# A change to a kernel

A Trainium2 kernel in Tile for eight cores. Each change is traced through the code before it is run; then its result is given, and at the end why.

## The inputs

From the reference program:

~~~python
kernel_name = 'mk_seq_postln_d2_jaxref_r8_374d21'
~~~

The reference program's inputs, by name, type and shape, before any split over the cores:

~~~text
L0_attn_x: bfloat16 [32, 256, 128]
L0_attn_W_qkv: bfloat16 [384, 128]
L0_attn_b_qkv: bfloat16 [384]
L0_attn_W_out: bfloat16 [128, 128]
L0_attn_b_out: bfloat16 [128]
L0_ffn_gate_w: bfloat16 [8, 128]
L0_ffn_w1: bfloat16 [8, 128, 128]
L0_ffn_b1: bfloat16 [8, 128]
L0_ffn_w2: bfloat16 [8, 128, 128]
L0_ffn_b2: bfloat16 [8, 128]
L0_ffn_w3: bfloat16 [8, 128, 128]
L0_ffn_b3: bfloat16 [8, 128]
L0_ffn_sw1: bfloat16 [128, 128]
L0_ffn_sb1: bfloat16 [128]
L0_ffn_sw2: bfloat16 [128, 128]
L0_ffn_sb2: bfloat16 [128]
L0_ffn_sw3: bfloat16 [128, 128]
L0_ffn_sb3: bfloat16 [128]
L1_attn_w_qkv: bfloat16 [128, 384]
L1_attn_b_qkv: bfloat16 [384]
L1_attn_w_out: bfloat16 [128, 128]
L1_attn_b_out: bfloat16 [128]
L1_attn_w_gate: bfloat16 [128, 128]
L1_attn_b_gate: bfloat16 [128]
L1_attn_pos_bias: bfloat16 [44, 16]
L1_ffn_gate_w: bfloat16 [8, 128]
L1_ffn_expert_w: bfloat16 [8, 128, 128]
~~~

## The kernel

This version passes the check below. Parts that the changes do not touch are left out, as marked.

~~~python
import numpy as np
import ml_dtypes
import concourse.bass as bass
import concourse.tile as tile
from concourse import mybir
F32 = mybir.dt.float32
BF = mybir.dt.bfloat16
OP = mybir.AluOpType
ACTF = mybir.ActivationFunctionType
AX = mybir.AxisListType
EPS = 1e-5
SLOTS = [4, 3, 2, 1, 0, 8, 6, 16, 12, 32, 24, 64, 48, 128, 96, 192]
PAD = 192
SHIFT, LIM, LOW, TB = (8.0, 20.0), (88.0, 100.0), (24.0, 50.0), 40.0
def input_shard_spec():
    return {"L0_attn_x": (("core_a", "core_b", "hbm"), None, None)}
def _bf(a):
    return np.asarray(a, np.float32).astype(ml_dtypes.bfloat16)
def _host_consts():
    h = np.arange(16)
    slopes = 2.0 ** (-h / 2.0)
    i = np.arange(128)
    T = np.exp(-slopes[None, :, None] * np.abs(i[:, None, None] - i[None, None, :]))
    T[:, 0:2] *= np.exp(TB)
    ident = np.eye(128)
    bones = np.zeros((128, 16))
    bones[np.arange(128), np.arange(128) // 8] = 1.0
    sel = np.zeros((128, 8, 128))
# ... lines 29 to 33 left out
    augq = np.zeros((4, 32, 256))
    augq[:, 8:12] = pat
    augq[:, 12:16] = pat
    augk = np.zeros((4, 4, 32, 256))
    r8 = np.sqrt(8.0)
    for g in range(4):
        for j in range(4):
            s = slopes[4 * g + j] * r8
            w = min(4 * g + j, 2) // 2
            cd, tb = r8 * (SHIFT[w] + (TB if w == 0 else 0.0)), r8 * SHIFT[w]
            v = np.stack([np.where(lo, -s, 0), np.where(lo, -tb - s * (128 - n), -cd), np.where(hi, -s, 0), np.where(hi, -tb - s * (n - 128), -cd)])
            vh = _bf(v).astype(np.float64)
            vl = v - vh
            augk[g, j, 8:12] = vh
            augk[g, j, 12:16] = vl
    rows = np.zeros((4, 8, 2, 4, 2, 256))
    rows[:, :, 0] = augq[:, None, 8:16, None, None].transpose(0, 2, 1, 3, 4, 5).reshape(4, 8, 1, 1, 256)
    rows[:, :, 1] = augk[:, :, 8:16].transpose(1, 2, 0, 3)[:, :, :, None]
    augq = augq.reshape(128, 256)
    augk = augk.transpose(1, 2, 0, 3)[:, :, 0:2].reshape(128, 512)
    c = np.concatenate([ident, bones, sel.reshape(128, 1024), augq, augk], axis=1)
    return _bf(c), _bf(T.reshape(128, 2048)), np.eye(128, dtype=np.float32), _bf(rows.reshape(32, 4096)), np.concatenate([np.abs(i[:, None, None] + np.array([0, 128])[None, :, None] - n[None, None, :]).astype(np.float32).reshape(128, 512), np.tile(-slopes * np.sqrt(8.0), (128, 1)).astype(np.float32)], axis=1)
C_ID, C_BO, C_SEL, C_AQ, C_AK, C_END = 0, 128, 144, 1168, 1424, 1936
def kernel(tc, ins, outs):
    nc = tc.nc
    out = outs[0]
    hc, hT, hI, hR, hD = _host_consts()
    d_c = nc.inline_tensor(hc, name="kc_consts")
    d_T = nc.inline_tensor(hT, name="kc_alibi")
    d_I = nc.inline_tensor(hI, name="kc_ident")
    d_D = nc.inline_tensor(hD, name="kc_dist")
    d_R = nc.inline_tensor(hR, name="kc_rows")
    V, S, P, G = nc.vector, nc.scalar, nc.tensor, nc.gpsimd
    from contextlib import ExitStack
    st = ExitStack()
    with st:
        cp = st.enter_context(tc.sbuf_pool(name="const", bufs=1))
        wp = st.enter_context(tc.sbuf_pool(name="work", bufs=2))
        ps = st.enter_context(tc.psum_pool(name="ps", bufs=1))
        dp = st.enter_context(tc.tile_pool(name="dr", bufs=1, space=bass.MemoryType.DRAM))
        def in_order(i):
            tc.stamp_issue_order_token(i.ins, "act_table")
        BUFS = {"ma": 1, "mb": 1, "s2": 2, "o": 2}
        def bank(tag, shape, dt=F32):
            return ps.tile(shape, dt, tag=tag, bufs=BUFS[tag], name=tag)
        stA = cp.tile([128, 128], BF, name="stA")
        stB = cp.tile([128, 128], BF, name="stB")
        wqe = cp.tile([128, 2, 2, 4, 32], BF, name="wqe")
        stE = cp.tile([128, 128], BF, name="stE")
        V.memset(stE[:], 0.0)
        V.memset(stA[:], 0.0)
        G.memset(wqe[:], 0.0)
        V.memset(stB[:], 0.0)
        x_sb = cp.tile([128, 8, 128], BF, name="x_sb")
        xv = ins["L0_attn_x"].rearrange("b (t p) c -> p (b t) c", p=128)
        cc_t = cp.tile([128, C_END], BF, name="cc_t")
        wq_sb = cp.tile([128, 3, 128], BF, name="wq_sb")
        bqkv = ins["L0_attn_b_qkv"]
        b1qkv = ins["L1_attn_b_qkv"]
        LD = nc.sync.dma_start
        sp_order = tc.manual_schedule(engines={mybir.EngineType.SP, mybir.EngineType.Pool, mybir.EngineType.PE, mybir.EngineType.DVE})
        sp_order.__enter__()
        LD(out=wq_sb[:], in_=ins["L0_attn_W_qkv"].rearrange("(k p) i -> p k i", p=128))
        S.dma_start(out=cc_t[:, 0:C_SEL], in_=d_c[:, 0:C_SEL])
        LD(out=x_sb[:, 0:4, :], in_=xv[:, 0:4, :])
        LD(out=stE[4:12, :].rearrange("g (j r) -> g j r", j=4)[:, :, 0:8], in_=bqkv[0:256].rearrange("(g j d) -> g j d", g=8, j=4))
        LD(out=stE[2:4, :], in_=bqkv[0:256].rearrange("(k c) -> k c", k=2))
        LD(out=stE[0:1, :], in_=ins["L0_attn_b_out"][:].unsqueeze(0))
        LD(out=stE[1:2, :], in_=bqkv[256:384].unsqueeze(0))
        S.dma_start(out=cc_t[:, C_AQ:C_END], in_=d_c[:, C_AQ:C_END])
        LD(out=cc_t[:, C_SEL:C_AQ], in_=d_c[:, C_SEL:C_AQ])
        T_sb = cp.tile([128, 16, 128], BF, name="T_sb")
        LD(out=T_sb[:, 0:4], in_=d_T[:, 0:512].rearrange("p (h n) -> p h n", h=4))
        q_A = wp.tile([128, 2, 2, 2, 256], BF, tag="xsq0", bufs=1, name="q_A")
        q_B = wp.tile([128, 2, 2, 2, 256], BF, tag="xsq1", bufs=1, name="q_B")
        q_C = cp.tile([128, 2, 4, 2, 256], BF, name="q_C")
        dR = d_R.rearrange("(j r) (k g m) -> j r k g m", j=4, k=2, g=4)
        LD(out=x_sb[:, 4:8, :], in_=xv[:, 4:8, :])
        for j in range(4):
            LD(out=q_B[32 * j + 8:32 * j + 16].rearrange("p k g b n -> p k g (b n)"), in_=dR[j][:, :, 2:4])
        LD(out=T_sb[:, 4:16], in_=d_T[:, 512:2048].rearrange("p (h n) -> p h n", h=12))
        idf = cp.tile([128, 128], F32, name="idf")
        w1_sb = cp.tile([128, 9, 128], BF, name="w1_sb")
        w3_sb = cp.tile([128, 9, 128], BF, name="w3_sb")
        w2_sb = cp.tile([128, 9, 128], BF, name="w2_sb")
        b2a = cp.tile([128, 128], BF, name="b2a")
        pbb = cp.tile([128, 44, 16], BF, name="pbb")
        wqkv1 = cp.tile([128, 384], BF, name="wqkv1")
        wg1 = cp.tile([128, 128], BF, name="wg1")
        wo1 = cp.tile([128, 128], BF, name="wo1")
        ew_sb = cp.tile([128, 8, 128], BF, name="ew_sb")
        vpad = dp.tile([4, PAD + 256, 128], BF, name="vpad")
        cdr = dp.tile([4, 8, 256], BF, name="cdr")
        zt = cp.tile([96, 256], BF, name="zt")
        wo_sb = cp.tile([128, 128], BF, name="wo_sb")
        mhalf = cp.tile([128, 4], F32, name="mhalf")
        def mid_loads():
            LD(out=wo_sb[:], in_=ins["L0_attn_W_out"][:, :])
            LD(out=pbb[:].rearrange("p a h -> p (a h)"), in_=ins["L1_attn_pos_bias"].rearrange("a h -> (a h)").partition_broadcast(128))
            for j in range(4):
                LD(out=q_C[32 * j + 8:32 * j + 16].rearrange("p k g b n -> p k g (b n)"), in_=dR[j])
        def late_loads():
            LD(out=stA[2:3, :], in_=ins["L1_attn_b_out"][:].unsqueeze(0))
            LD(out=stA[3:4, :].rearrange("o (d h) -> o d h", d=8), in_=b1qkv[256:384].rearrange("(h d) -> d h", h=16).unsqueeze(0), allow_slow_non_contiguous=True)
            for nm, r, k in [("L0_ffn_b1", 0, 8), ("L0_ffn_sb1", 8, 1), ("L0_ffn_b3", 9, 8), ("L0_ffn_sb3", 17, 1), ("L0_ffn_gate_w", 18, 8), ("L1_ffn_gate_w", 26, 8)]:
                LD(out=stB[r:r + k, :], in_=ins[nm][:].unsqueeze(0) if k == 1 else ins[nm][:, :])
            LD(out=stB[34:36, :], in_=b1qkv[0:256].rearrange("(k c) -> k c", k=2))
            LD(out=stB[36:37, :].rearrange("o (d h) -> o d h", d=8), in_=ins["L1_attn_b_gate"][:].rearrange("(h d) -> d h", h=16).unsqueeze(0), allow_slow_non_contiguous=True)
            G.memset(mhalf[:], -0.5)
            LD(out=idf[:], in_=d_I[:, :])
            G.memset(b2a[:], 0.0)
            for t, a, b in ((w1_sb, "L0_ffn_w1", "L0_ffn_sw1"), (w3_sb, "L0_ffn_w3", "L0_ffn_sw3"), (w2_sb, "L0_ffn_w2", "L0_ffn_sw2")):
                LD(out=t[:, 8, :], in_=ins[b][:, :])
                LD(out=t[:, 0:8, :], in_=ins[a].rearrange("e d i -> d e i"))
            LD(out=b2a[0:8, :], in_=ins["L0_ffn_b2"][:, :])
            LD(out=b2a[8:9, :], in_=ins["L0_ffn_sb2"][:].unsqueeze(0))
            LD(out=wqkv1[:], in_=ins["L1_attn_w_qkv"][:, :])
            LD(out=wg1[:], in_=ins["L1_attn_w_gate"][:, :])
            wov = ins["L1_attn_w_out"].rearrange("(h d) o -> d h o", h=16)
            for d in range(8):
                LD(out=wo1[16 * d:16 * d + 16, :], in_=wov[d])
            LD(out=ew_sb[:], in_=ins["L1_ffn_expert_w"].rearrange("e d c -> d e c"))
            G.memset(zt[:], 0.0)
            for b in range(4):
                LD(out=vpad[b, 0:PAD, :].rearrange("(p r) c -> p (r c)", p=96), in_=zt[:])
        ident = cc_t[:, C_ID:C_ID + 128]
        bones = cc_t[:, C_BO:C_BO + 16]
        augq = cc_t[:, C_AQ:C_AQ + 256]
        augk = cc_t[:, C_AK:C_AK + 512].rearrange("p (g n) -> p g n", g=2)
        sel = cc_t[:, C_SEL:C_SEL + 1024].rearrange("p (e m) -> p e m", e=8)
        pw = bank("ma", [128, 3, 128], BF)
        for k in range(3):
            P.transpose(pw[:, k, :], wq_sb[:, k, :], ident)
        for k in range(2):
            V.tensor_copy(out=wqe[:, k, :, :, 0:8], in_=pw[:, k, 0:64].rearrange("p (g j d) -> p g j d", g=2, j=4))
        wqT = cp.tile([128, 3, 128], BF, name="wqT")
        S.copy(wqT[:], pw[:])
        wvT = wqT[:, 2, :]
        xT = cp.tile([128, 1024], BF, name="xT")
        def load_xT(hf):
            px = bank("ma" if hf else "mb", [128, 4, 128], BF)
            for t in range(4):
                P.transpose(px[:, t, :], x_sb[:, 4 * hf + t, :], ident)
            yield
            V.tensor_copy(out=xT[:, hf * 512:(hf + 1) * 512], in_=px[:].rearrange("p t c -> p (t c)"))
        for _ in load_xT(0):
            pass
        pst = bank("o", [128, 128], BF)
        P.transpose(pst[:], stE[:], ident)
        colA = cp.tile([128, 16], F32, name="colA")
        S.copy(colA[:], pst[:, 0:16])
        def bias_mm(dst, row, start, stop=False, lo=0, hi=128):
            P.matmul(dst, lhsT=sel[:, row, :], rhs=(stE if row < 2 else stA)[:, lo:hi], start=start, stop=stop, skip_group_check=True)
        colB = cp.tile([128, 40], F32, name="colB")
        gTb = cp.tile([128, 8], BF, name="gTb")
        bgh = cp.tile([128, 1], F32, name="bgh")
        woT = cp.tile([128, 128], BF, name="woT")
        def woT_prep():
            p3 = bank("mb", [128, 128], BF)
            P.transpose(p3[:], wo_sb[:], ident)
            yield
            V.tensor_copy(out=woT[:], in_=p3[:])
        def late_prep():
            p2 = bank("mb", [128, 128], BF)
            P.transpose(p2[:], stB[:], ident)
            yield
            V.tensor_copy(out=colB[:], in_=p2[:, 0:40])
            V.tensor_copy(out=gTb[:], in_=p2[:, 18:26])
            V.tensor_scalar(out=bgh[:], in0=colB[:, 36:37], scalar1=0.5, scalar2=None, op0=OP.mult)
        va = cp.tile([128, 8, 16, 9], BF, name="va")
        G.memset(va[:, :, :, 8:9], 1.0)
        def proj_v(hf):
            t = 4 * hf
            pv = bank("ma", [128, 4, 128])
            for u in range(4):
                if u == 2:
                    yield
                P.matmul(pv[:, u, :], lhsT=xT[:, (t + u) * 128:(t + u + 1) * 128], rhs=wvT, start=True, stop=False, skip_group_check=True)
                bias_mm(pv[:, u, :], 1, False, True)
            yield
            V.tensor_copy(out=va[:, t:t + 4, :, 0:8], in_=pv[:].rearrange("p t (h d) -> p t h d", h=16))
        def proj_qk(g, ks=(0, 1)):
            for k in ks:
                pq = bank("mb" if k else "ma", [128, 512])
                P.matmul(pq[:], lhsT=wqe[:, k, g, :, :].rearrange("p j r -> p (j r)"), rhs=xT[:, 0:512], start=True, stop=True)
                aug = augq if k == 0 else augk[:, g, :]
                V.scalar_tensor_tensor(
                    out=q_A[:, k, g], in0=pq[:].rearrange("p (b n) -> p b n", b=2),
                    scalar=colA[:, 4 + 4 * k + g:5 + 4 * k + g], in1=aug.unsqueeze(1).to_broadcast([128, 2, 256]),
                    op0=OP.add, op1=OP.add)
        qk_dr = dp.tile([2, 128, 2, 2, 256], BF, name="qk_dr")
        SQ = []
        DK = [None, None]
        def dense_qk(hf, ks=(0, 1)):
            if 0 in ks:
                DK[hf] = wp.tile([128, 2, 512], BF, tag="dk", bufs=1, name="dk")
            dk = DK[hf]
            for k in ks:
                pq = bank("ma" if hf else "o", [128, 512])[:]
                P.matmul(pq, lhsT=wqT[:, k, :], rhs=xT[:, hf * 512:(hf + 1) * 512], start=True, stop=True)
                if hf == 0:
                    S.activation(out=dk[:, k, :], in_=pq, func=ACTF.Identity, bias=colA[:, 2 + k:3 + k])
                else:
                    yield
                    V.tensor_scalar(out=dk[:, k, :], in0=pq, scalar1=colA[:, 2 + k:3 + k], scalar2=None, op0=OP.add)
            LD(out=qk_dr[hf].rearrange("c k i n -> c k (i n)"), in_=dk[:])
            if hf == 0:
                SQ.append(wp.tile([128, 2, 3, 512], BF, tag="cB", bufs=2, name="sq"))
            G.tensor_tensor(out=SQ[0][:, hf, 0:2], in0=dk[:], in1=dk[:], op=OP.mult)
            G.tensor_tensor(out=SQ[0][:, hf, 2], in0=dk[:, 0], in1=dk[:, 1], op=OP.mult)
            src = qk_dr[hf].rearrange("(g j d) k i n -> j d k g (i n)", g=4, j=4)
            for j in range(4):
                if hf == 0:
                    LD(out=q_B[32 * j:32 * j + 8].rearrange("p k g b n -> p k g (b n)"), in_=src[j][:, :, 2:4])
                else:
                    LD(out=q_C[32 * j:32 * j + 8].rearrange("p k g b n -> p k g (b n)"), in_=src[j])
        def qk(k, g, b, r):
            return q_C[r, k, g, b - 2] if b >= 2 else (q_A[r, k, g, b] if g < 2 else q_B[r, k, g - 2, b])
        flag = cp.tile([1, 1], mybir.dt.int32, name="flag")
        mask = cp.tile([128, 1], mybir.dt.int32, name="mask")
        ones16 = cp.tile([16, 128], BF, name="ones16")
        G.memset(ones16[:], 1.0)
        lims = cp.tile([16, 2], F32, name="lims")
        nbones = cp.tile([128, 16], BF, name="nbones")
        G.tensor_scalar(out=nbones[:], in0=bones, scalar1=-1.0, scalar2=None, op0=OP.mult)
        for sl_, w in ((slice(0, 16), 1), (slice(0, 2), 0)):
            G.memset(lims[sl_, 0:1], 8.0 * LIM[w] ** 2)
            G.memset(lims[sl_, 1:2], 8.0 ** 0.5 * LOW[w])
        at_all = cp.tile([128, 4, 2, 128], BF, name="at_all")
        G.memset(at_all[:], 0.0)
        def bound():
            sq = SQ[0]
            n2 = bank("mb", [128, 8, 3, 16])
            for u in range(8):
                for k in range(3):
                    P.matmul(n2[:, u, k, :], lhsT=sq[:, u // 4, k, (u % 4) * 128:(u % 4) * 128 + 128], rhs=nbones[:] if k == 2 else bones, start=True, stop=True)
            yield
            m2 = wp.tile([128, 3, 16], BF, tag="m2", bufs=1, name="m2")
            V.tensor_reduce(out=m2[:], in_=n2[:].rearrange("p u k h -> p k h u"), axis=AX.X, op=OP.max)
            yield
            pt = bank("mb", [16, 3, 128], BF)
            for k in range(3):
                P.transpose(pt[:, k, :], m2[:, k, :], ident)
            yield
            mm = wp.tile([16, 3], F32, tag="mm", bufs=1, name="mm")
            V.tensor_reduce(out=mm[:], in_=pt[:], axis=AX.X, op=OP.max)
            ok = wp.tile([16, 1], BF, tag="ok", bufs=1, name="ok")
            V.tensor_scalar(out=ok[:], in0=mm[:, 0:1], scalar1=mm[:, 1:2], scalar2=lims[:, 0:1], op0=OP.mult, op1=OP.is_le)
            V.scalar_tensor_tensor(out=ok[:], in0=mm[:, 2:3], scalar=lims[:, 1:2], in1=ok[:], op0=OP.is_le, op1=OP.mult)
            yield
            pc = bank("mb", [128, 1])
            P.matmul(pc[:], lhsT=ones16[:], rhs=ok[:], start=True, stop=True)
            yield
            V.tensor_scalar(out=flag[:], in0=pc[0:1, :], scalar1=15.5, scalar2=None, op0=OP.is_le)
            V.tensor_scalar(out=mask[:], in0=pc[:], scalar1=15.5, scalar2=None, op0=OP.is_ge)
            yield
        def slow_attn():
            r8 = float(8 ** 0.5)
            unsafe = nc.values_load(flag[0:1, 0:1], min_val=0, max_val=1)
            with tc.If(unsafe != 0):
                qkx = wp.tile([8, 2, 16, 256], BF, tag="prod", bufs=1, name="qkx")
                fb = wp.tile([128, 2048], F32, tag="cB", bufs=2, name="fb")
                hb = wp.tile([128, 2048], BF, tag="vs", bufs=6, name="hb")
                dist = fb[:, 0:512].rearrange("p (t m) -> p t m", t=2)
                LD(out=fb[:, 0:528], in_=d_D[:, :])
                with tc.For_i(0, 2, 1) as fh:
                    with tc.For_i(0, 2, 1) as fi:
                        for k in range(2):
                            LD(out=qkx[:, k].unsqueeze(2), in_=qk_dr[bass.ds(fh, 1), :, k, bass.ds(fi, 1), :].rearrange("a (h d) i n -> d h (a i) n", h=16))
                        vv = hb[:, 1024:1280].rearrange("p (t h d) -> p t h d", t=2, h=16)
                        V.tensor_copy(out=vv, in_=va[:, bass.ds(fh * 4 + fi * 2, 2), :, 0:8])
                        with tc.For_i(0, 8, 1) as hp:
                            for nb in range(2):
                                s = bank("ma", [128, 2, 256])
                                z = fb[:, 528:1040].rearrange("p (j m) -> p j m", j=2)
                                sml = fb[:, 1040:1046]
                                for j in range(2):
                                    P.matmul(s[:, j, :], lhsT=qkx[:, 0, bass.ds(hp * 2 + j, 1), nb * 128:nb * 128 + 128].rearrange("d a n -> d (a n)"), rhs=qkx[:, 1, bass.ds(hp * 2 + j, 1), :].rearrange("d a n -> d (a n)"), start=True, stop=True)
                                for j in range(2):
                                    V.scalar_tensor_tensor(out=z[:, j, :], in0=dist[:, nb, :], scalar=fb[:, bass.ds(hp * 2 + (512 + j), 1)], in1=s[:, j, :], op0=OP.mult, op1=OP.add)
                                V.tensor_reduce(out=sml[:, 0:2], in_=z, axis=AX.X, op=OP.max)
                                V.tensor_scalar(out=sml[:, 2:4], in0=sml[:, 0:2], scalar1=-1.0 / r8, scalar2=None, op0=OP.mult)
                                p = hb[:, 0:512].rearrange("p (j m) -> p j m", j=2)
                                for j in range(2):
                                    in_order(S.activation(out=p[:, j, :], in_=z[:, j, :], func=ACTF.Exp, scale=1.0 / r8, bias=sml[:, 2 + j:3 + j], accum_out=sml[:, 4 + j:5 + j]))
                                pt = bank("mb", [128, 2, 2, 128], BF)
                                for j in range(2):
                                    for mb in range(2):
                                        P.transpose(pt[:, j, mb, :], p[:, j, mb * 128:mb * 128 + 128], ident)
                                pT = hb[:, 512:1024].rearrange("p (j t n) -> p j t n", j=2, t=2)
                                V.tensor_copy(out=pT, in_=pt[:])
# ... lines 325 to 331 left out
        x1 = cp.tile([128, 8, 128], F32, name="x1")
        def layer_norm(z, dst, nt, eng, sfx=""):
            stt = wp.tile([128, nt, 6], F32, tag="bnst" + sfx, bufs=1, name="bnst")
            mv = wp.tile([128, nt, 2], F32, tag="bnmv" + sfx, bufs=1, name="bnmv")
            rs = wp.tile([128, nt], F32, tag="rs" + sfx, bufs=1, name="rs")
# ... lines 337 to 343 left out
            if "S" in eng:
                nm = wp.tile([128, nt], F32, tag="nm" + sfx, bufs=1, name="nm")
                V.scalar_tensor_tensor(out=nm[:], in0=mv[:, :, 0], scalar=-1.0, in1=rs[:], op0=OP.mult, op1=OP.mult)
            for t in range(nt):
                if eng[t % len(eng)] == "V":
                    V.tensor_scalar(out=dst[:, t, :], in0=z[:, t, :], scalar1=mv[:, t, 0:1], scalar2=rs[:, t:t + 1], op0=OP.subtract, op1=OP.mult)
                else:
                    S.activation(out=dst[:, t, :], in_=z[:, t, :], func=ACTF.Identity, scale=rs[:, t:t + 1], bias=nm[:, t:t + 1])
            yield
        seqg = [(0, 0), (1, 0), (0, 1), (1, 1), (0, 2), (0, 3), (1, 2), (1, 3)] + [(b, g) for b in (2, 3) for g in range(4)]
        pairs = [(b, g, pr) for b, g in seqg for pr in range(2)]
        sq, o_seq = {}, {}
        def scores(n):
            if n >= len(pairs):
                return
            b, g, pr = pairs[n]
            s = sq[n] = bank("s2", [128, 2, 2, 256])
            for mb in range(2):
                for jj in range(2):
                    j = 2 * pr + jj
                    r = slice(32 * j, 32 * j + 16)
                    P.matmul(s[:, jj, mb, :], lhsT=qk(1, g, b, r)[:, mb * 128:mb * 128 + 128], rhs=qk(0, g, b, r), start=True, stop=True, tile_position=(32 * j, 0))
        def values(b, h, o, p):
            for jj in range(2):
                for nb in range(2):
                    for mb in range(2):
                        P.matmul(o[:, nb, h + jj, :], lhsT=p[:, jj, mb, nb * 128:nb * 128 + 128], rhs=va[:, 2 * b + mb, h + jj, :], start=(mb == 0), stop=(mb == 1))
        def attn0_run(hook):
            for n, (b, g, pr) in enumerate(pairs):
                if b not in o_seq:
                    o_seq[b] = bank("o", [128, 2, 16, 9])
                o, s = o_seq[b], sq.pop(n)
                p = wp.tile([128, 2, 2, 256], BF, tag="p", bufs=4, name="p")
                in_order(S.activation(out=p[:], in_=s[:], func=ACTF.Exp, scale=float(8 ** -0.5)))
                h = 4 * g + 2 * pr
                diag = bass.AP(tensor=p[:].tensor, offset=p[:].offset, ap=[p[:].ap[0], [512, 2], [384, 2], [1, 128]])
                V.tensor_tensor(out=diag, in0=diag, in1=T_sb[:, h:h + 2, :].unsqueeze(2).to_broadcast([128, 2, 2, 128]), op=OP.mult)
                scores(n + 2)
                if n:
                    values(*prev)
                prev = (b, h, o, p)
                hook(n)
            values(*prev)
        def attn0_fin(b):
            mt = ("ma", "mb")[b % 2]
            o = o_seq[b]
            r = wp.tile([128, 2, 16], F32, tag="rec", name="rec")
            V.reciprocal(out=r[:], in_=o[:, :, :, 8])
            at = wp.tile([128, 2, 16, 8], BF, tag="at", name="at")
# ... lines 393 to 399 left out
            aT = wp.tile([128, 2, 128], BF, tag="aT", name="aT")
# ... lines 401 to 413 left out
        cTs = [cp.tile([128, 512], BF, name=f"cT{h}") for h in range(2)]
        def prep_cT():
            for h in range(2):
                G.memset(cTs[h][:], 0.0)
                G.memset(cTs[h][0:9, :], 1.0)
        def xpose32(src, nt, mt, sfx):
            px = bank(mt, [128, nt, 128])
            for t in range(nt):
                P.transpose(px[:, t, :], src[:, t, :], idf[:])
            xf = wp.tile([128, nt * 128], F32, tag="xf" + sfx, bufs=1, name="xf")
            S.copy(xf[:], px[:].rearrange("p t c -> p (t c)"))
            xh = wp.tile([128, nt * 128], BF, tag="xh" + sfx, bufs=1, name="xh")
            S.copy(xh[:], px[:].rearrange("p t c -> p (t c)"))
            return xh, xf
        def router(l, nt, xh, xf, mt, sfx, res):
            def wt(nm, shape, dt=F32):
                return wp.tile(shape, dt, tag=nm + sfx, bufs=1, name=nm)
# ... lines 431 to 475 left out
        def c_rows(b, c, mt):
            hf, i = divmod(b, 2)
            pc = bank(mt, [8, 2, 128], BF)
            for t in range(2):
                P.transpose(pc[:, t, :], c[:, t, :], ident)
            yield
            cT, cB, sl_ = cTs[hf], CB[hf], slice(256 * i, 256 * i + 256)
            V.tensor_copy(out=cT[0:8, sl_], in_=pc[:].rearrange("p t c -> p (t c)"))
            nc.sync.dma_start(out=cdr[b], in_=cT[0:8, sl_])
            nc.sync.dma_start(out=cB[:, :, sl_], in_=cdr[b].partition_broadcast(128))
            yield
        def run(g):
            for _ in g:
                pass
        x2 = cp.tile([128, 8, 128], F32, name="x2")
        XB, CB, Y0 = [None, None], [None, None], [None, None]
        def ffn0_pre(b):
            hf, i = divmod(b, 2)
            mt, sfx = ("ma", "mb")[i], "f%d" % i
            if i == 0:
                XB[hf] = wp.tile([128, 512], BF, tag="xb%d" % hf, bufs=1, name="xb")
                CB[hf] = wp.tile([128, 8, 512], BF, tag="cB", bufs=2, name="cB")
# ... lines 498 to 503 left out
            xl = wp.tile([128, 256], BF, tag="xl" + sfx, bufs=1, name="xl")
# ... lines 505 to 508 left out
        def ffn0(hf, lo, hi):
# ... lines 510 to 514 left out
            for i in range(lo, hi):
                e = order[i]
                hh = bank("s2", [128, 2, 512])
                P.matmul(hh[:, 0], lhsT=w1_sb[:, e, :], rhs=xb1[:], start=True, stop=True)
                P.matmul(hh[:, 1], lhsT=w3_sb[:, e, :], rhs=xb1[:], start=True, stop=True)
                sl = wp.tile([128, 512], BF, tag="sl", bufs=4, name="sl")
                in_order(S.activation(out=sl[:], in_=hh[:, 0], func=ACTF.Silu, bias=colB[:, e:e + 1]))
                gg = wp.tile([128, 512], BF, tag="gg", bufs=4, name="gg")
                h3 = wp.tile([128, 512], BF, tag="h3", bufs=3, name="h3")
                S.activation(out=h3[:], in_=hh[:, 1], func=ACTF.Identity, bias=colB[:, 9 + e:10 + e])
                V.tensor_tensor(out=gg[:], in0=h3[:], in1=sl[:], op=OP.mult)
                if e < 8:
                    (G if i in (1, 3, 5, 7) else V).tensor_tensor(out=gg[:], in0=gg[:], in1=cB[:, e, :], op=OP.mult)
                for t in range(4):
                    P.matmul(y[:, t, :], lhsT=gg[:, t * 128:(t + 1) * 128], rhs=w2_sb[:, e, :], start=(i == 0 and t == 0), stop=False, skip_group_check=True)
                if i == 1:
                    for t in range(4):
                        P.matmul(y[:, t, :], lhsT=cT[:, t * 128:(t + 1) * 128], rhs=b2a[:], start=False, stop=False, skip_group_check=True)
                if i == 3:
                    for t in range(4):
                        P.matmul(y[:, t, :], lhsT=idf[:], rhs=x1[:, 4 * hf + t, :], start=False, stop=False, skip_group_check=True)
        def ffn0_ln(hf):
            yield from layer_norm(Y0[hf][:], x2[:, 4 * hf:4 * hf + 4, :], 4, "SV", "y")
        Mb = cp.tile([128, 17, 16], BF, name="Mb")
        Wb = cp.tile([128, 17, 16], BF, name="Wb")
        wgp = cp.tile([128, 8, 16], BF, name="wgp")
        wvp = cp.tile([128, 8, 16], BF, name="wvp")
        wo1h = cp.tile([128, 128], BF, name="wo1h")
        ewT = cp.tile([128, 8, 128], BF, name="ewT")
        def l1_prep():
            pv_, tmp = pbb[:], cp.tile([128, 17, 16], F32, name="ptmp")
            wf = cp.tile([128, 17, 16], F32, name="wf")
            df = cp.tile([128, 44, 16], F32, name="df")
            one = [(slice(3, 4), slice(1, 2)), (slice(1, 2), slice(3, 4)), (slice(6, 15, 2), slice(7, 24, 4)), (slice(15, 16), slice(27, 28))]
            two = [(slice(2, 3), slice(5, 6), slice(2, 3)), (slice(0, 1), slice(9, 10), slice(6, 7)), (slice(5, 14, 2), slice(13, 30, 4), slice(10, 27, 4))]
            zt2 = cp.tile([128, 2, 16], F32, name="zt2")
            def far(a):
                return a[:, 32:44, :].rearrange("p (j u) h -> p h j u", u=4)[:, :, :, 1:4]
            def fold(src, dst, op):
                for s_, t_ in one:
                    G.tensor_copy(out=dst[:, s_, :], in_=src[:, t_, :])
                for s_, t_, u_ in two:
                    V.tensor_tensor(out=dst[:, s_, :], in0=src[:, t_, :], in1=src[:, u_, :], op=op)
                yield
                V.tensor_reduce(out=dst[:, 4, :], in_=src.rearrange("p (j u) h -> p h j u", u=4)[:, :, :, 0], axis=AX.X, op=op)
                yield
                V.tensor_reduce(out=zt2[:, 0, :], in_=far(src), axis=AX.XY, op=op)
                V.tensor_reduce(out=zt2[:, 1, :], in_=src[:, 30:32, :].rearrange("p i h -> p h i"), axis=AX.X, op=op)
                V.tensor_tensor(out=dst[:, 16, :], in0=zt2[:, 0, :], in1=zt2[:, 1, :], op=op)
                yield
# ... lines 565 to 586 left out
        def ew_prep():
            for q in range(2):
                pe = bank("mb", [128, 4, 128], BF)
                for e in range(4):
                    P.transpose(pe[:, e, :], ew_sb[:, 4 * q + e, :], ident)
                S.copy(ewT[:, 4 * q:4 * q + 4, :], pe[:])
                yield
        kp = [cp.tile([128, 2, PAD + 256], BF, name=f"kp{i}") for i in range(2)]
# ... lines 595 to 597 left out
        GA = [None, None]
        def attn1_pre(hf):
# ... lines 600 to 602 left out
            x2T = wp.tile([128, 512], BF, tag="x2T", name="x2T")
# ... lines 604 to 609 left out
            v1 = wp.tile([128, 4, 128], BF, tag="v1", name="v1")
            S.copy(v1[:], pv[:])
            vs = [wp.tile([128, 16, 128], BF, tag="vs", bufs=6, name="vs") for _ in range(4)]
# ... lines 613 to 628 left out
            q1 = wp.tile([128, 2, 256], BF, tag="q1", name="q1")
# ... lines 630 to 634 left out
            prod = wp.tile([128, 16, 2, 256], BF, tag="prod", bufs=1, name="prod")
            kt = kp[hf]
            def pr_mul(eng, s_, n):
                step = 0 if n == 1 else SLOTS[s_] - SLOTS[s_ + 1]
                w = PAD + 256
                k_ap = bass.AP(tensor=kt[:].tensor, offset=kt[:, :, PAD - SLOTS[s_]:].offset, ap=[kt[:].ap[0], [step, n], [w, 2], [1, 256]])
                eng.tensor_tensor(out=prod[:, s_:s_ + n], in0=q1[:].unsqueeze(1).to_broadcast([128, n, 2, 256]), in1=k_ap, op=OP.mult)
# ... lines 642 to 650 left out
        TG = [None, None]
        def gate1(hf):
            pg = bank("ma", [128, 512])
            P.matmul(pg[:], lhsT=wgp[:].rearrange("p d h -> p (d h)"), rhs=A1[hf][2][:], start=True, stop=True)
            TG[hf] = wp.tile([128, 512], BF, tag="tg", name="tg")
            S.activation(out=TG[hf][:], in_=pg[:], func=ACTF.Tanh, scale=0.5, bias=bgh[:])
            yield
        every = cp.tile([128, 4, 8, 256], BF, name="every")
        OF = [cp.tile([128, 2, 128], BF, name=f"of{q}") for q in range(4)]
        def late(q):
# ... lines 661 to 663 left out
            def wt(nm, shape, dt=F32):
                return wp.tile(shape, dt, tag=nm + sfx, bufs=1, name=nm)
# ... lines 666 to 689 left out
            for t in range(2):
                u = 2 * i + t
                pvt = wp.tile([128, 16, 8, 16], BF, tag="pvt", bufs=2, name="pvt")
# ... lines 693 to 715 left out
            for w in range(2):
# ... lines 717 to 720 left out
                cB = wp.tile([128, 4, 256], BF, tag="cBl", bufs=2, name="cBl")
# ... lines 722 to 729 left out
        def gather_all():
            ov = out.rearrange("(r q) n c -> q r (n c)", q=4)
            with tc.collective(replica_groups=[list(range(8))], shared_outs=[every[:]], sems=4) as cc:
                for q in range(4):
                    cc.remote_dma_broadcast_einops(every[:, q], OF[q][:].rearrange("p t c -> p (t c)"), remote_sem=cc.sems[q], repeat="R p f -> S p R f")
                for q in range(4):
                    cc.wait_inc(cc.sems[q], 16, acquire=[every[:, q]])
                    nc.sync.dma_start(out=ov[q].rearrange("r (p f) -> p r f", p=128), in_=every[:, q])
        def merge(jobs):
            done, active, steps = set(), {}, {}
            while len(done) < len(jobs):
                for nm, mk, after in jobs:
# ... lines 742 to 750 left out
                    except StopIteration:
                        done.add(nm)
        def seq(*gs):
            for g in gs:
                yield from g
        def ffn0_steps(hf):
            for e in range(9):
                ffn0(hf, e, e + 1)
                yield
        fin = [seq(attn0_fin(b), ffn0_pre(b)) for b in range(4)]
        l1p = l1_prep()
        def once(f):
            f()
            yield
        chains = [(1, load_xT(1)), (3, dense_qk(1)), (5, once(late_loads)), (6, proj_v(1)), (7, once(prep_cT)), (8, bound()),
                  (9, woT_prep()), (14, once(slow_attn)), (14, fin[0]), (17, fin[1]), (15, late_prep()), (25, fin[2])]
        l1_at = (6, 7, 8, 9, 20, 21)
        def hook(n):
            if n in l1_at:
                next(l1p)
            for s_, g in chains:
                if s_ <= n:
                    next(g, None)
        proj_qk(0)
        for _ in dense_qk(0):
            pass
        mid_loads()
        proj_qk(1, (0,))
        scores(0)
        scores(1)
        proj_qk(1, (1,))
        run(proj_v(0))
        attn0_run(hook)
        run(l1p)
        sp_order.__exit__(None, None, None)
        with tc.high_priority():
            merge([("c%d" % i, (lambda g=g: g), ()) for i, (_, g) in enumerate(chains)] + [("fin3", lambda: fin[3], ())])
        merge([
            ("f0", lambda: ffn0_steps(0), ()),
            ("ew", lambda: ew_prep(), (("f0", 0),)),
            ("f1", lambda: ffn0_steps(1), (("f0", 0),)),
            ("a0", lambda: seq(ffn0_ln(0), attn1_pre(0)), (("f0", 0),)),
            ("g0", lambda: gate1(0), (("a0", 0), ("f1", 0))),
            ("s0", lambda: late(0), (("g0", 0),)),
            ("a1", lambda: seq(ffn0_ln(1), attn1_pre(1), gate1(1)), (("f1", 0),)),
            ("s1", lambda: late(1), (("s0", 3),)),
# ... lines 797 to 801 left out
~~~

## The check

Each version is built for the chip and then run in the instruction-level simulator with its race detector on. The run must end, and the outputs must be finite and agree with the reference within bounds. A version can fail by a data race, a semaphore race, a deadlock, NaN or inf, wrong values, a read of memory that it has not written, or a refusal by the build. The simulator fills memory that was never written with NaN and refuses most reads of bytes that still belong to an earlier tile. Tile gives a tile its slot at its first write; tiles of one tag take their slots in the order in which the code first writes them, while other ready work may be reordered; a deadlock over slots is found when the kernel is built. The race detector takes semaphore waits and drains, with what follows from them, as order. Queue order serves between TensorE's matmuls and transposes, except in the row-tile case below; on another engine it does not order a compute instruction's write after an earlier compute instruction's read, whatever the distance. It also counts as data races, when nothing orders them, two engines on one PSUM bank and 32-partition quadrant, reads included; two matmuls from different row tiles of one tiling mode into one bank and quadrant; and two Pool instructions in which different Q7 cores both read or both write the same 16 partitions, the cores being counted from each operand's start partition. A wait on an engine's compute instruction covers its earlier compute instructions. Most reads of SBUF or PSUM bytes last written under another tensor's name are refused, padding included.

## Change 1, to the kernel above

~~~diff
--- before.py
+++ after.py
@@ -49,11 +49,11 @@
     rows = np.zeros((4, 8, 2, 4, 2, 256))
     rows[:, :, 0] = augq[:, None, 8:16, None, None].transpose(0, 2, 1, 3, 4, 5).reshape(4, 8, 1, 1, 256)
     rows[:, :, 1] = augk[:, :, 8:16].transpose(1, 2, 0, 3)[:, :, :, None]
-    augq = augq.reshape(128, 256)
-    augk = augk.transpose(1, 2, 0, 3)[:, :, 0:2].reshape(128, 512)
-    c = np.concatenate([ident, bones, sel.reshape(128, 1024), augq, augk], axis=1)
+    spread = np.zeros((128, 128))
+    spread[np.arange(32), np.arange(32) // 8 * 32 + 8 + np.arange(32) % 8] = 1.0
+    c = np.concatenate([ident, bones, spread, sel.reshape(128, 1024)], axis=1)
     return _bf(c), _bf(T.reshape(128, 2048)), np.eye(128, dtype=np.float32), _bf(rows.reshape(32, 4096)), np.concatenate([np.abs(i[:, None, None] + np.array([0, 128])[None, :, None] - n[None, None, :]).astype(np.float32).reshape(128, 512), np.tile(-slopes * np.sqrt(8.0), (128, 1)).astype(np.float32)], axis=1)
-C_ID, C_BO, C_SEL, C_AQ, C_AK, C_END = 0, 128, 144, 1168, 1424, 1936
+C_ID, C_BO, C_SP, C_SEL, C_END = 0, 128, 144, 272, 1296
 def kernel(tc, ins, outs):
     nc = tc.nc
     out = outs[0]
@@ -81,9 +81,17 @@
         wqe = cp.tile([128, 2, 2, 4, 32], BF, name="wqe")
         stE = cp.tile([128, 128], BF, name="stE")
         V.memset(stE[:], 0.0)
+        G.memset(wqe[:], 0.0)
+        kM = wp.tile([128, 4, 2, 4, 256], BF, tag="prod", bufs=1, name="kM")
+        q_AB = wp.tile([128, 2, 2, 2, 256], BF, tag="xsq0", bufs=1, name="q_AB")
+        q_A, q_B = q_AB[:, 0], q_AB[:, 1]
+        q_C = wp.tile([128, 4, 2, 256], BF, tag="xsq1", bufs=1, name="q_C")
+        V.memset(kM[:, 0:1], 0.0)
+        V.memset(kM[:, 1:2], 0.0)
         V.memset(stA[:], 0.0)
-        G.memset(wqe[:], 0.0)
         V.memset(stB[:], 0.0)
+        G.memset(kM[:, 2:4], 0.0)
+        G.memset(q_B[:], 0.0)
         x_sb = cp.tile([128, 8, 128], BF, name="x_sb")
         xv = ins["L0_attn_x"].rearrange("b (t p) c -> p (b t) c", p=128)
         cc_t = cp.tile([128, C_END], BF, name="cc_t")
@@ -95,22 +103,22 @@
         sp_order.__enter__()
         LD(out=wq_sb[:], in_=ins["L0_attn_W_qkv"].rearrange("(k p) i -> p k i", p=128))
         S.dma_start(out=cc_t[:, 0:C_SEL], in_=d_c[:, 0:C_SEL])
+        dR = d_R.rearrange("(j r) (k g i m) -> j r k g i m", j=4, k=2, g=4, i=2)
+        rt = cp.tile([32, 2, 2, 512], BF, name="rt")
+        S.dma_start(out=rt[:], in_=d_R.rearrange("r (k g m) -> r k g m", k=2, g=4)[:, :, 0:2])
         LD(out=x_sb[:, 0:4, :], in_=xv[:, 0:4, :])
         LD(out=stE[4:12, :].rearrange("g (j r) -> g j r", j=4)[:, :, 0:8], in_=bqkv[0:256].rearrange("(g j d) -> g j d", g=8, j=4))
         LD(out=stE[2:4, :], in_=bqkv[0:256].rearrange("(k c) -> k c", k=2))
         LD(out=stE[0:1, :], in_=ins["L0_attn_b_out"][:].unsqueeze(0))
         LD(out=stE[1:2, :], in_=bqkv[256:384].unsqueeze(0))
-        S.dma_start(out=cc_t[:, C_AQ:C_END], in_=d_c[:, C_AQ:C_END])
-        LD(out=cc_t[:, C_SEL:C_AQ], in_=d_c[:, C_SEL:C_AQ])
+        LD(out=cc_t[:, C_SEL:C_END], in_=d_c[:, C_SEL:C_END])
         T_sb = cp.tile([128, 16, 128], BF, name="T_sb")
         LD(out=T_sb[:, 0:4], in_=d_T[:, 0:512].rearrange("p (h n) -> p h n", h=4))
-        q_A = wp.tile([128, 2, 2, 2, 256], BF, tag="xsq0", bufs=1, name="q_A")
-        q_B = wp.tile([128, 2, 2, 2, 256], BF, tag="xsq1", bufs=1, name="q_B")
-        q_C = cp.tile([128, 2, 4, 2, 256], BF, name="q_C")
-        dR = d_R.rearrange("(j r) (k g m) -> j r k g m", j=4, k=2, g=4)
         LD(out=x_sb[:, 4:8, :], in_=xv[:, 4:8, :])
         for j in range(4):
-            LD(out=q_B[32 * j + 8:32 * j + 16].rearrange("p k g b n -> p k g (b n)"), in_=dR[j][:, :, 2:4])
+            LD(out=q_B[32 * j + 8:32 * j + 16], in_=dR[j][:, 0, 2:4])
+        for j in range(4):
+            LD(out=kM[32 * j + 8:32 * j + 16, 2:4, :, j, :], in_=dR[j][:, 1, 2:4])
         LD(out=T_sb[:, 4:16], in_=d_T[:, 512:2048].rearrange("p (h n) -> p h n", h=12))
         idf = cp.tile([128, 128], F32, name="idf")
         w1_sb = cp.tile([128, 9, 128], BF, name="w1_sb")
@@ -131,7 +139,7 @@
             LD(out=wo_sb[:], in_=ins["L0_attn_W_out"][:, :])
             LD(out=pbb[:].rearrange("p a h -> p (a h)"), in_=ins["L1_attn_pos_bias"].rearrange("a h -> (a h)").partition_broadcast(128))
             for j in range(4):
-                LD(out=q_C[32 * j + 8:32 * j + 16].rearrange("p k g b n -> p k g (b n)"), in_=dR[j])
+                LD(out=q_C[32 * j + 8:32 * j + 16], in_=dR[j][:, 0])
         def late_loads():
             LD(out=stA[2:3, :], in_=ins["L1_attn_b_out"][:].unsqueeze(0))
             LD(out=stA[3:4, :].rearrange("o (d h) -> o d h", d=8), in_=b1qkv[256:384].rearrange("(h d) -> d h", h=16).unsqueeze(0), allow_slow_non_contiguous=True)
@@ -141,6 +149,7 @@
             LD(out=stB[36:37, :].rearrange("o (d h) -> o d h", d=8), in_=ins["L1_attn_b_gate"][:].rearrange("(h d) -> d h", h=16).unsqueeze(0), allow_slow_non_contiguous=True)
             G.memset(mhalf[:], -0.5)
             LD(out=idf[:], in_=d_I[:, :])
+        def weight_loads():
             G.memset(b2a[:], 0.0)
             for t, a, b in ((w1_sb, "L0_ffn_w1", "L0_ffn_sw1"), (w3_sb, "L0_ffn_w3", "L0_ffn_sw3"), (w2_sb, "L0_ffn_w2", "L0_ffn_sw2")):
                 LD(out=t[:, 8, :], in_=ins[b][:, :])
@@ -158,8 +167,6 @@
                 LD(out=vpad[b, 0:PAD, :].rearrange("(p r) c -> p (r c)", p=96), in_=zt[:])
         ident = cc_t[:, C_ID:C_ID + 128]
         bones = cc_t[:, C_BO:C_BO + 16]
-        augq = cc_t[:, C_AQ:C_AQ + 256]
-        augk = cc_t[:, C_AK:C_AK + 512].rearrange("p (g n) -> p g n", g=2)
         sel = cc_t[:, C_SEL:C_SEL + 1024].rearrange("p (e m) -> p e m", e=8)
         pw = bank("ma", [128, 3, 128], BF)
         for k in range(3):
@@ -176,12 +183,7 @@
                 P.transpose(px[:, t, :], x_sb[:, 4 * hf + t, :], ident)
             yield
             V.tensor_copy(out=xT[:, hf * 512:(hf + 1) * 512], in_=px[:].rearrange("p t c -> p (t c)"))
-        for _ in load_xT(0):
-            pass
-        pst = bank("o", [128, 128], BF)
-        P.transpose(pst[:], stE[:], ident)
         colA = cp.tile([128, 16], F32, name="colA")
-        S.copy(colA[:], pst[:, 0:16])
         def bias_mm(dst, row, start, stop=False, lo=0, hi=128):
             P.matmul(dst, lhsT=sel[:, row, :], rhs=(stE if row < 2 else stA)[:, lo:hi], start=start, stop=stop, skip_group_check=True)
         colB = cp.tile([128, 40], F32, name="colB")
@@ -202,6 +204,7 @@
             V.tensor_scalar(out=bgh[:], in0=colB[:, 36:37], scalar1=0.5, scalar2=None, op0=OP.mult)
         va = cp.tile([128, 8, 16, 9], BF, name="va")
         G.memset(va[:, :, :, 8:9], 1.0)
+        G.memset(q_C[:], 0.0)
         def proj_v(hf):
             t = 4 * hf
             pv = bank("ma", [128, 4, 128])
@@ -212,15 +215,28 @@
                 bias_mm(pv[:, u, :], 1, False, True)
             yield
             V.tensor_copy(out=va[:, t:t + 4, :, 0:8], in_=pv[:].rearrange("p t (h d) -> p t h d", h=16))
-        def proj_qk(g, ks=(0, 1)):
-            for k in ks:
-                pq = bank("mb" if k else "ma", [128, 512])
-                P.matmul(pq[:], lhsT=wqe[:, k, g, :, :].rearrange("p j r -> p (j r)"), rhs=xT[:, 0:512], start=True, stop=True)
-                aug = augq if k == 0 else augk[:, g, :]
-                V.scalar_tensor_tensor(
-                    out=q_A[:, k, g], in0=pq[:].rearrange("p (b n) -> p b n", b=2),
-                    scalar=colA[:, 4 + 4 * k + g:5 + 4 * k + g], in1=aug.unsqueeze(1).to_broadcast([128, 2, 256]),
-                    op0=OP.add, op1=OP.add)
+        PQ = {}
+        def aug_rows(g):
+            if g == 0:
+                t = bank("s2", [128, 2, 512])
+                PQ[g] = [t[:, 0], t[:, 1]]
+            else:
+                PQ[g] = [bank("ma", [128, 512])[:], bank("mb", [128, 512])[:]]
+            for k in range(2):
+                P.matmul(PQ[g][k], lhsT=cc_t[0:32, C_SP:C_SP + 128], rhs=rt[:, k, g], start=True, stop=False)
+        def proj_qk(g):
+            for k in range(2):
+                P.matmul(PQ[g][k], lhsT=wqe[:, k, g, :, :].rearrange("p j r -> p (j r)"), rhs=xT[:, 0:512], start=False, stop=True)
+            V.tensor_scalar(out=q_A[:, g].rearrange("p b n -> p (b n)"), in0=PQ[g][0], scalar1=colA[:, 4 + g:5 + g], scalar2=None, op0=OP.add)
+            for j in range(4):
+                r = slice(32 * j, 32 * j + 32)
+                src, dst, bias = PQ[g][1][r, :].rearrange("p (b n) -> p b n", b=2), kM[r, g, :, j, :], colA[r, 8 + g:9 + g]
+                if g == 0 and j < 2:
+                    S.activation(out=dst, in_=src, func=ACTF.Identity, bias=bias)
+                else:
+                    V.tensor_scalar(out=dst, in0=src, scalar1=bias, scalar2=None, op0=OP.add)
+                if j != 3:
+                    yield
         qk_dr = dp.tile([2, 128, 2, 2, 256], BF, name="qk_dr")
         SQ = []
         DK = [None, None]
@@ -241,14 +257,21 @@
                 SQ.append(wp.tile([128, 2, 3, 512], BF, tag="cB", bufs=2, name="sq"))
             G.tensor_tensor(out=SQ[0][:, hf, 0:2], in0=dk[:], in1=dk[:], op=OP.mult)
             G.tensor_tensor(out=SQ[0][:, hf, 2], in0=dk[:, 0], in1=dk[:, 1], op=OP.mult)
-            src = qk_dr[hf].rearrange("(g j d) k i n -> j d k g (i n)", g=4, j=4)
             for j in range(4):
+                src = qsrc(hf, j)
                 if hf == 0:
-                    LD(out=q_B[32 * j:32 * j + 8].rearrange("p k g b n -> p k g (b n)"), in_=src[j][:, :, 2:4])
+                    LD(out=q_B[32 * j:32 * j + 8], in_=src[:, 0, 2:4])
+                    for i in range(2):
+                        LD(out=kM[32 * j:32 * j + 8, 2:4, i, j, :], in_=src[:, 1, 2:4, i])
                 else:
-                    LD(out=q_C[32 * j:32 * j + 8].rearrange("p k g b n -> p k g (b n)"), in_=src[j])
-        def qk(k, g, b, r):
-            return q_C[r, k, g, b - 2] if b >= 2 else (q_A[r, k, g, b] if g < 2 else q_B[r, k, g - 2, b])
+                    LD(out=q_C[32 * j:32 * j + 8], in_=src[:, 0])
+        def qsrc(hf, j):
+            return qk_dr[hf].rearrange("(g j d) k i n -> j d k g i n", g=4, j=4)[j]
+        def next_keys(i):
+            for j in range(4):
+                LD(out=kM[32 * j:32 * j + 8, :, i, j, :], in_=qsrc(1, j)[:, 1, :, i])
+        def q_of(g, b):
+            return q_C[:, g, b - 2] if b >= 2 else (q_A[:, g, b] if g < 2 else q_B[:, g - 2, b])
         flag = cp.tile([1, 1], mybir.dt.int32, name="flag")
         mask = cp.tile([128, 1], mybir.dt.int32, name="mask")
         ones16 = cp.tile([16, 128], BF, name="ones16")
@@ -291,24 +314,24 @@
             r8 = float(8 ** 0.5)
             unsafe = nc.values_load(flag[0:1, 0:1], min_val=0, max_val=1)
             with tc.If(unsafe != 0):
-                qkx = wp.tile([8, 2, 16, 256], BF, tag="prod", bufs=1, name="qkx")
+                qkx = wp.tile([8, 2, 2, 256], BF, tag="vs", bufs=6, name="qkx")
                 fb = wp.tile([128, 2048], F32, tag="cB", bufs=2, name="fb")
                 hb = wp.tile([128, 2048], BF, tag="vs", bufs=6, name="hb")
                 dist = fb[:, 0:512].rearrange("p (t m) -> p t m", t=2)
                 LD(out=fb[:, 0:528], in_=d_D[:, :])
                 with tc.For_i(0, 2, 1) as fh:
                     with tc.For_i(0, 2, 1) as fi:
-                        for k in range(2):
-                            LD(out=qkx[:, k].unsqueeze(2), in_=qk_dr[bass.ds(fh, 1), :, k, bass.ds(fi, 1), :].rearrange("a (h d) i n -> d h (a i) n", h=16))
                         vv = hb[:, 1024:1280].rearrange("p (t h d) -> p t h d", t=2, h=16)
                         V.tensor_copy(out=vv, in_=va[:, bass.ds(fh * 4 + fi * 2, 2), :, 0:8])
                         with tc.For_i(0, 8, 1) as hp:
+                            for k in range(2):
+                                LD(out=qkx[:, k].unsqueeze(2), in_=qk_dr[bass.ds(fh, 1), bass.ds(hp * 16, 16), k, bass.ds(fi, 1), :].rearrange("a (h d) i n -> d h (a i) n", h=2))
                             for nb in range(2):
                                 s = bank("ma", [128, 2, 256])
                                 z = fb[:, 528:1040].rearrange("p (j m) -> p j m", j=2)
                                 sml = fb[:, 1040:1046]
                                 for j in range(2):
-                                    P.matmul(s[:, j, :], lhsT=qkx[:, 0, bass.ds(hp * 2 + j, 1), nb * 128:nb * 128 + 128].rearrange("d a n -> d (a n)"), rhs=qkx[:, 1, bass.ds(hp * 2 + j, 1), :].rearrange("d a n -> d (a n)"), start=True, stop=True)
+                                    P.matmul(s[:, j, :], lhsT=qkx[:, 0, j, nb * 128:nb * 128 + 128], rhs=qkx[:, 1, j, :], start=True, stop=True)
                                 for j in range(2):
                                     V.scalar_tensor_tensor(out=z[:, j, :], in0=dist[:, nb, :], scalar=fb[:, bass.ds(hp * 2 + (512 + j), 1)], in1=s[:, j, :], op0=OP.mult, op1=OP.add)
                                 V.tensor_reduce(out=sml[:, 0:2], in_=z, axis=AX.X, op=OP.max)
@@ -360,9 +383,7 @@
             s = sq[n] = bank("s2", [128, 2, 2, 256])
             for mb in range(2):
                 for jj in range(2):
-                    j = 2 * pr + jj
-                    r = slice(32 * j, 32 * j + 16)
-                    P.matmul(s[:, jj, mb, :], lhsT=qk(1, g, b, r)[:, mb * 128:mb * 128 + 128], rhs=qk(0, g, b, r), start=True, stop=True, tile_position=(32 * j, 0))
+                    P.matmul(s[:, jj, mb, :], lhsT=kM[:, g, b % 2, 2 * pr + jj, mb * 128:mb * 128 + 128], rhs=q_of(g, b), start=True, stop=True)
         def values(b, h, o, p):
             for jj in range(2):
                 for nb in range(2):
@@ -519,7 +540,7 @@
                 P.matmul(hh[:, 1], lhsT=w3_sb[:, e, :], rhs=xb1[:], start=True, stop=True)
                 sl = wp.tile([128, 512], BF, tag="sl", bufs=4, name="sl")
                 in_order(S.activation(out=sl[:], in_=hh[:, 0], func=ACTF.Silu, bias=colB[:, e:e + 1]))
-                gg = wp.tile([128, 512], BF, tag="gg", bufs=4, name="gg")
+                gg = wp.tile([128, 512], BF, tag="gg", bufs=8, name="gg")
                 h3 = wp.tile([128, 512], BF, tag="h3", bufs=3, name="h3")
                 S.activation(out=h3[:], in_=hh[:, 1], func=ACTF.Identity, bias=colB[:, 9 + e:10 + e])
                 V.tensor_tensor(out=gg[:], in0=h3[:], in1=sl[:], op=OP.mult)
@@ -762,8 +783,21 @@
         def once(f):
             f()
             yield
-        chains = [(1, load_xT(1)), (3, dense_qk(1)), (5, once(late_loads)), (6, proj_v(1)), (7, once(prep_cT)), (8, bound()),
-                  (9, woT_prep()), (14, once(slow_attn)), (14, fin[0]), (17, fin[1]), (15, late_prep()), (25, fin[2])]
+        aug_rows(0)
+        run(load_xT(0))
+        pst = bank("o", [128, 128], BF)
+        P.transpose(pst[:], stE[:], ident)
+        S.copy(colA[:], pst[:, 0:16])
+        run(proj_qk(0))
+        run(dense_qk(0))
+        mid_loads()
+        scores(0)
+        scores(1)
+        aug_rows(1)
+        g1 = proj_qk(1)
+        next(g1)
+        chains = [(0, g1), (1, load_xT(1)), (3, dense_qk(1)), (5, once(late_loads)), (10, once(lambda: next_keys(0))), (14, once(lambda: next_keys(1))), (14, once(weight_loads)), (6, proj_v(1)), (7, once(prep_cT)), (8, bound()),
+                  (9, woT_prep()), (14, once(slow_attn)), (14, fin[0]), (17, fin[1]), (15, late_prep()), (26, fin[2])]
         l1_at = (6, 7, 8, 9, 20, 21)
         def hook(n):
             if n in l1_at:
@@ -771,14 +805,6 @@
             for s_, g in chains:
                 if s_ <= n:
                     next(g, None)
-        proj_qk(0)
-        for _ in dense_qk(0):
-            pass
-        mid_loads()
-        proj_qk(1, (0,))
-        scores(0)
-        scores(1)
-        proj_qk(1, (1,))
         run(proj_v(0))
         attn0_run(hook)
         run(l1p)
~~~

### Trace

1. Hunks in order.
 - `_host_consts`: `augq`/`augk` columns leave `c`; a 128-column `spread` enters; `C_END` is 1296.
 - Setup: `kM` (tag `prod`), `q_AB` (`xsq0`) and `q_C` (`xsq1`), with memsets; the `wqe` memset moves.
 - Loads: `rt` and the load of `kM` are new; the loads of `q_B` and `q_C` are reshaped; `late_loads` is split, giving `weight_loads`.
 - `aug_rows`/`proj_qk`: two-matmul accumulation in an `s2` tile (g=0) or in `ma` and `mb` (g=1), evacuated by V and S.
 - `dense_qk`, `qsrc`, `next_keys`, `q_of`: new DRAM reads into `kM`.
 - `slow_attn`: `qkx` moves to tag `vs` and is loaded per `hp`.
 - `scores`: K=128, no tile position. `gg`: bufs 8. Chains: new order and trip numbers.

2. Constants. Is the width right? 128+16+128+1024 = 1296, and `cc_t[:, C_SEL:C_END]` covers 272 to 1296, the whole of `sel`. `spread` sends row p = 8j+r to column 32j+8+r. `d_R` has rows (j r), so `lhsT=cc_t[0:32, C_SP:C_SP+128]` with `rt[:, k, g]` puts row (j,r) on partition 32j+8+r. The one-hot weights and bf16 rows are exact in fp32. `C_SP` = 144 lies in the first load, `0:C_SEL`. Closed.

3. Shapes. `rt` is [32,2,2,512], as is the source with m=512, sliced `0:2`. `dR[j]` is r,k,g,i,m; `dR[j][:, 1, 2:4]` is [8,2,2,256], matching `kM[..., 2:4, :, j, :]`. `qsrc` gives d,k,g,i,n; `src[:, 1, 2:4, i]` is [8,2,256], `qsrc(1, j)[:, 1, :, i]` is [8,4,256], and `src[:, 0]` is [8,4,2,256] for `q_C`. All match.

4. Could a K=128 product read an unwritten row? `kM` groups 0 and 1 are zeroed by V, groups 2 and 3 by G; every partition and j is covered. For j, only partitions 32j to 32j+31 are filled afterwards. `q_A` takes all 128 rows from `PQ`. `q_B` is zeroed by `G.memset(q_B[:], 0.0)` and `q_C` by its own memset, each before its DMA loads. Partitions 16 to 31 of a block are zero because `wqe` and `stE` are zero there and `spread` has no column there. The sum over 128 rows therefore equals the old 16-row sum.

5. Accumulation. The first matmul has `start=True, stop=False`, the second `start=False, stop=True`. Can another start fall in the same bank between them? For g=0, `load_xT(0)` uses `mb` and `pst` uses `o`, while `PQ[0]` fills two `s2` banks, one per k. For g=1 the second pair follows at once in `ma` and `mb`. The Trainium skill's PSUM page says that `first_mm` clears only its own bank's bits on the quadrants written, so the partial sums survive. The K=32 matmul starts at row 0 and the other uses the whole array: different tiling modes, whereas the check names different row tiles of one mode. Closed by that wording.

6. Evacuation. In g=0, S reads quadrants 0 and 1 of `PQ[0][1]` and V quadrants 2 and 3; V's read of `PQ[0][0]` is in another bank. Input, scalar `colA[r, 8+g]` and output share one start partition, 32j. `8+g` is the old `4+4k+g` with k=1. The PSUM operand is the only tensor input. No bank and quadrant is shared by unordered engines.

7. Bank slots. `s2` has 2 slots: `PQ[0]`, scores(0), scores(1). scores(1) needs `PQ[0]` released, and `run(proj_qk(0))` emits all its readers first. Does `run(proj_v(0))` block on `ma`? Its `ma` tile waits for `PQ[1][0]`, whose only reader, the `q_A` write, is emitted by `next(g1)`; it is free. `PQ[1][1]` holds `mb` until hook 2, and the next `mb` user is `bound` at hook 8. `load_xT(1)` takes `ma` at hook 1, after `pv` is copied. PSUM is 1+1+4+2 = 8 banks. No cycle.

8. Are group 1 keys ready? j=0 is written by `next(g1)`, j=1 at hook 0, j=2 at hook 1, j=3 at hook 2. scores(4), pair (0,1,0), is emitted at n=2 before hook 2 and reads j=0,1. scores(5) comes at n=3 and reads j=2,3. Each write precedes its read in code, so Tile sees read-after-write.

9. Does key replacement hit live keys? Batch 0 ends at pairs 10 and 11; scores(11) is emitted at n=9, and `next_keys(0)` runs in hook 10. Batch 1 ends at pair 15; scores(15) is emitted at n=13, and `next_keys(1)` runs in hook 14. scores(16), batch 2, is emitted at n=14 and needs i=0, replaced at 10. scores(24), batch 3, is emitted at n=22. `qk_dr[1]` is written on the third `dense_qk(1)` step, hook 5. Positional rows 8 to 15 do not depend on i and stay. The SP queue waits only on work emitted earlier, such as those matmuls, so it cannot block them.

10. Tag reuse. `prod`: 4·2·4·256 bf16 is 16 KiB, the size of the later `prod` in `attn1_pre`, which runs after `attn0_run`. `qkx` would have met a live `kM` at hook 14, but it is now in `vs`; `qkx` and `hb` take 2 of 6 slots. `q_C` holds `xsq1` until scores(31) at n=29, later than the old `q_B`. Does any tile of that tag begin before then? The printed lines show none. `ffn0_pre` passes suffix "f%d", which would make other tags; any other users would lie in lines left out, so nothing is concluded.

11. `weight_loads` moves from trip 5 to 14. `idf`, `mhalf`, `stA` and `stB` stay in `late_loads`, ahead of fin[0] (14) and `late_prep` (15). `w1_sb` and its fellows are read in `ffn0`, after the run. `l1_prep` takes trips 6, 7, 8, 9, then 20 and 21. Its printed first fold has three yields and reads `pbb`, loaded in `mid_loads`. Trip 9 enters unprinted lines; a read of `wg1` or `wqkv1` there would precede its load. That cannot be settled from the printed lines.

12. `slow_attn`: `bass.ds(hp * 16, 16)` ends at 128 for hp=7; `h=2` gives [8,2,1,256], equal to `qkx[:, k].unsqueeze(2)`. The static index j replaces hp*2+j correctly, and both k are loaded before the matmuls.

13. Space: `cc_t` −1280 bytes, old `q_C` −8192, `rt` +4096, `gg` +4096. The net is −1280 bytes, so no refusal follows.

14. Forecast: no printed line leads to a failure. The riskiest new access is the overwriting of `kM` by `next_keys`, closed by scores(11) and scores(15) being emitted at n=9 and n=13. Remaining doubts are any unseen users of `xsq1` (a slot cycle) and trip 9 of `l1_prep`. A pass is the likeliest result.

Verdict before the run: it passes the check (chance of passing: 75 in 100).

### Result

The version passed the check.

## Why change 1 passed

A near version read memory that it had not written, or went out of bounds:

~~~text
concourse.bass_interp.WorkerFailure: Worker process crashed during simulation: 1 (exit code 1), 2 (exit code 1), 3 (exit code 1), 4 (exit code 1), 5 (exit code 1), 6 (exit code 1), 7 (exit code 1), 8 (exit code 1)
Worker 1 raised RuntimeError: Attempt to read data for sbuf tensor q_C_115 (id: 13) accessed memory that's partially uninitialized
(The other workers' errors are in this exception's `raised`, and on stderr.)
~~~

From that version to this one (the hunks that bear on the fault; 11 others are left out):

~~~diff
--- before.py
+++ after.py
@@ -81,13 +82,14 @@
         stE = cp.tile([128, 128], BF, name="stE")
         V.memset(stE[:], 0.0)
+        G.memset(wqe[:], 0.0)
+        kM = wp.tile([128, 4, 2, 4, 256], BF, tag="prod", bufs=1, name="kM")
+        q_AB = wp.tile([128, 2, 2, 2, 256], BF, tag="xsq0", bufs=1, name="q_AB")
+        q_A, q_B = q_AB[:, 0], q_AB[:, 1]
+        q_C = wp.tile([128, 4, 2, 256], BF, tag="xsq1", bufs=1, name="q_C")
+        V.memset(kM[:, 0:1], 0.0)
+        V.memset(kM[:, 1:2], 0.0)
         V.memset(stA[:], 0.0)
-        G.memset(wqe[:], 0.0)
-        kM = wp.tile([128, 2, 4, 4, 256], BF, tag="prod", bufs=1, name="kM")
-        q_A = cp.tile([128, 2, 2, 256], BF, name="q_A")
-        q_B = cp.tile([128, 2, 2, 256], BF, name="q_B")
-        q_C = cp.tile([128, 4, 2, 256], BF, name="q_C")
-        V.memset(kM[:, :, 0:2], 0.0)
-        V.memset(kM[:, :, 2:4], 0.0)
         V.memset(stB[:], 0.0)
+        G.memset(kM[:, 2:4], 0.0)
         G.memset(q_B[:], 0.0)
         x_sb = cp.tile([128, 8, 128], BF, name="x_sb")
@@ -212,4 +205,5 @@
         va = cp.tile([128, 8, 16, 9], BF, name="va")
         G.memset(va[:, :, :, 8:9], 1.0)
+        G.memset(q_C[:], 0.0)
         def proj_v(hf):
             t = 4 * hf
~~~

The deciding rule comes from the message and the check: a matmul's read touching unwritten bytes is refused. The old score matmuls read only `slice(32 * j, 32 * j + 16)`. The new ones read `q_of(g, b)` over all 128 partitions, so zeros in `kM` remove foreign heads from the sum only if every row of the queries holds a finite written value.

For batches 2 and 3, `dense_qk(1)` writes rows 32j to 32j+7 of `q_C` and `mid_loads` rows 32j+8 to 32j+15. Rows 32j+16 to 32j+31, half the tile, come from nowhere except `G.memset(q_C[:], 0.0)`. It stands before both loads in code order, so Tile places the DMA rows over the zeros.

The near version declared `q_C = cp.tile(...)`, zeroed `q_B` and `kM`, and its diff shows no memset of `q_C`; this version's diff adds it. Its message names `q_C_115` as "partially uninitialized", which fits those 64 partitions. The message does not name the reading instruction; the `q_C` operand of the batch 2 or 3 score matmul is likely. The first printed hunk also moves `q_C` from its own `cp` tile to tag `xsq1`, which writes none of its bytes; the rest of that hunk changes the layouts, pools and memsets of other tiles, which the message does not name. The 11 left-out hunks are not shown.

The trace in hindsight. Step 4 decided it: it asked whether a K=128 product reads an unwritten row and closed `q_C` by "its own memset, each before its DMA loads". Recounted: rows 16 to 31 of each 32-row block need the memset; scores(11) is emitted at n=9 and scores(15) at n=13; `prod` is 16 KiB; the net space is −1280 bytes. Step 14 named `next_keys` as the riskiest access, while the near version broke on `q_C`. Steps 10 and 11 left any other `xsq1` users and trip 9 of `l1_prep` open, on left-out lines; the pass settles both for the build and simulator. The chip was not run.

To carry over. When a matmul that read a partition slice is widened to all 128 partitions, with zeros in one operand masking the rest, check that every row of the other operand is also written before the first read.
